# Two-layer graph attention over 4096 nodes with a guarded general path

A Trainium2 kernel in raw Bass, and a series of changes to it. Each change is traced through the code, then its result is given.

Five engine programs run in one `nc.Block` and are ordered only by explicit semaphores; a `Chain` makes its engine wait for the completion of each chained instruction. Layer 0 works through `UNITS`: sign masks are produced into four ring slots, PE multiplies them with values split into three BF16 parts and accumulates in PSUM, and DVE sums the parts and closes the rows. Layer 1 takes runs of four 128-row tiles; PE accumulates each tile in the bank pair `2 * t` and `2 * t + 1`, and DVE evacuates it in `take_tile`. Meanwhile `search_piece` scans the adjacency and the values, `sum_up` condenses the findings into `seen`, and SP turns them through DRAM into `seen_row`. `decide` then sets `flag`, and every engine that runs a general program branches into it only when `flag` is 1.

## The inputs

The reference program's inputs, by name, type and shape:

~~~text
x: float32 [4096, 128]
adj: int32 [4096, 4096]
L0_gnn_W: float32 [128, 128]
L0_gnn_a: float32 [1, 4, 64]
L1_gnn_a: float32 [256, 1]
~~~

## The kernel

This version passes the check below. Parts that the changes do not touch are left out, as marked.

~~~python
import concourse.bass as bass
from concourse import mybir
from contextlib import ExitStack
F32, BF16, FP8, I32, U8 = (mybir.dt.float32, mybir.dt.bfloat16, mybir.dt.float8e4, mybir.dt.int32, mybir.dt.uint8)
ALU = mybir.AluOpType
ACT = mybir.ActivationFunctionType
AXX = mybir.AxisListType.X
P = 128
SLOPE = 0.2
NEG_INF = 9.0e15
EPS = 1e-7
MAX_NORM = 1.0 - 0.001
LN_EPS = 1e-5
BANK = 512
PARTS = 3
TWO = 0x40
TWOS_NEGATIVE = 0xC0C0C0C0 - (1 << 32)
NOT_ONE = 0xC7C7C7C7 - (1 << 32)
LARGEST_SCORE = 60.0
LARGEST_VALUE = 1.0e5
class Chain:
    def __init__(self, engine, semaphore, before=0):
        self.engine, self.semaphore, self.before, self.count = engine, semaphore, before, 0
    def __call__(self, instruction):
        self.count += 1
        instruction.then_inc(self.semaphore, 1)
        self.engine.wait_ge(self.semaphore, self.before + self.count)
def two_layer_gat(nc, x, adj, W, a0, a1, out):
    N, F = x.shape
    H, D = a0.shape[1], a0.shape[2] // 2
    T = N // P
    TT = T // 2
    x_rows = x.rearrange("(t p k) f -> p t k f", p=P, k=2)
    out_rows = out.rearrange("(t p k) f -> p t k f", p=P, k=2)
    adj_rows = adj.rearrange("(t p k) j -> t k p j", p=P, k=2)
    CHUNK_TILES = [4, 8, 8, 8, 4]
    NC = len(CHUNK_TILES)
    CHUNK_AT = [sum(CHUNK_TILES[:c]) for c in range(NC)]
    UNIT = 4096
    WORDS = UNIT // 4
    JUS = [UNIT // (n * P) for n in CHUNK_TILES]
    UHS = [T // ju for ju in JUS]
    UNITS = [(c, h, g) for c in range(NC) for h in range(H) for g in range(UHS[c])]
    FIRST_UNIT = [sum(H * n for n in UHS[:c]) for c in range(NC)]
    U = len(UNITS)
    SLOTS = 4
# ... lines 47 to 49 left out
    LONG_ACT = "AAAVAAAAVAAAVAAAAVAAAVAAAAVAAAVA"
    LONG_DIRECT = "DDDDDDDDDD-D--------D-----------"
    ACT_CODE = "AAVAAVAAVAAVAVAA" + 3 * LONG_ACT + "AAVAVAAVAVAVAVAV"
    DIRECT_CODE = "DDDD-DD-D-DD----" + 3 * LONG_DIRECT + "DDDDDDDDDD-D----"
    ON_ACT = [who == "A" for who in ACT_CODE]
    DIRECT = [how == "D" for how in DIRECT_CODE]
    assert len(ON_ACT) == len(DIRECT) == U
    CTMAX = max(CHUNK_TILES)
    CMAX = CTMAX * P
    TURN = 2 * P
    LATE_MASKS = 16768
    RT = 4
    R = RT * P
    NR = T // RT
    GT = 8
    NG = T // GT
    EARLY_TILES, MIDDLE_TILES = (0, 20), (20, 28)
    LATE_TILES = (28, T)
    score_rows = nc.dram_tensor("score_rows", (2 * H, N), F32, kind="Internal").ap()
    score_rows1 = nc.dram_tensor("score_rows1", (2, N), F32, kind="Internal").ap()
    values_kept = nc.dram_tensor("values_kept", (P, T, F), F32, kind="Internal").ap()
    adj_small = nc.dram_tensor("adj_small", (N, N), FP8, kind="Internal").ap()
    masks_kept = nc.dram_tensor("masks_kept", (NR, P, TT, R // 2), I32, kind="Internal").ap()
    seen_kept = nc.dram_tensor("seen_kept", (P, 1), F32, kind="Internal").ap()
    ctx = ExitStack()
    with ctx:
        def sb(name, shape, dt=F32, where=ctx):
            return where.enter_context(nc.sbuf_tensor(name, shape, dt))
        def sem(name):
            return ctx.enter_context(nc.semaphore(name))
        def sems(*names):
            return [sem(n) for n in names]
        def one(ap):
            return ap.rearrange("p a b -> p (a b)")
        def flat(ap):
            return ap.rearrange("p t f -> p (t f)")
        def over(ap, tiles, width):
            return ap.rearrange("p (t o) -> p t o", o=1).broadcast_to([P, tiles, width])
        ident = sb("ident", [P, P])
        ones = sb("ones", [P, P])
        feat = sb("feat", [P, T, F])
        a1_spread = sb("a1_spread", [P, 2, F])
        scores = sb("scores", [P, T, 2 * H])
        factors = sb("factors", [P, H, T, 2])
        mean_values = sb("mean_values", [P, F])
        mean_values1 = sb("mean_values1", [P, F])
        var = sb("var", [P, T])
        dots = sb("dots", [P, 2, T])
        inv_std = sb("inv_std", [P, T])
        ratio = sb("ratio", [P, T])
        scores1 = sb("scores1", [P, T, 2])
        factors1 = sb("factors1", [P, 1, T, 2])
        weights1 = sb("weights1", [P, 4, T])
        small = sb("small", [P, 8, RT])
        stats = sb("stats", [P, CTMAX, 8])
        mean_var = sb("mean_var", [P, CTMAX, 2])
        inverse = sb("inverse", [P, 2, H, CTMAX])
        seen = sb("seen", [P, 8])
        seen_row = sb("seen_row", [1, P])
        flag = sb("flag", [1, 1], I32)
        bank = [ctx.enter_context(nc.psum_tensor(f"bank{i}", [P, BANK], F32)) for i in range(8)]
        layer0 = ExitStack()
        moving = sb("moving", [P, H, T, W0], BF16, layer0)
        raw_masks = sb("raw_masks", [P, T * CMAX], FP8, layer0)
        masks = sb("masks", [P, T * CMAX + 384], FP8, layer0)
        ring = sb("ring", [P, SLOTS, 2, UNIT], FP8, layer0)
        s_rows = sb("s_rows", [P, 2, CMAX], F32, layer0)
        evac = sb("evac", [P, H, CTMAX, 2, K0], F32, layer0)
        mixed = sb("mixed", [P, H, CTMAX, K0], F32, layer0)
        attended = sb("attended", [P, CTMAX, F], F32, layer0)
        work = sb("work", [P, T * K0], F32, layer0)
        part = sb("part", [P, T * K0], F32, layer0)
        weights = sb("weights", [P, 3, H, T], F32, layer0)
        neg_d = sb("neg_d", [P, H, T], F32, layer0)
# ... lines 124 to 188 left out
        def act_count(u):
            return sum(ON_ACT[:u])
        def direct_count(u):
            return sum(DIRECT[:u])
        def is_last(u):
            c, h, g = UNITS[u]
            return g == UHS[c] - 1
        def open_count(u):
            return sum(not is_last(v) for v in range(u))
        def pairs_before(c, h):
            return sum(H * n // 2 for n in CHUNK_TILES[:c]) + h * CHUNK_TILES[c] // 2
        def groups_cleaned(c):
            return sum(UHS[:c])
        def turns_before(c):
            return sum(n * P // TURN for n in CHUNK_TILES[:c])
        def wait_unit_done(engine, u):
            if u < 0:
                return
            c, h, g = UNITS[u]
            if is_last(u):
                engine.wait_ge(acc_ready, pairs_before(c, h) + CHUNK_TILES[c] // 2)
            else:
                engine.wait_ge(unit_done, open_count(u + 1))
        def wait_raw(engine, c):
            for n in range(turns_before(c), turns_before(c + 1)):
                engine.wait_ge(raw_in[n % 4], 16 * (n // 4 + 1))
        def wait_small_adj(engine, n):
            engine.wait_ge(small_adj_in[n % 8], 16 * (n // 8 + 1))
        def wait_s(engine, c, h):
            k = H * c + h
            engine.wait_ge(s_in[k % 2], 16 * (k // 2 + 1))
        def of_tile(ap, j, rows, lo, hi):
            return ap.rearrange("p (t i k) -> p t k i", k=2, i=rows)[:, j // 2, j % 2, lo:hi]
        def chunk_masks(c):
            at = LATE_MASKS if c == NC - 1 else 0
            return masks[:, at:at + T * CHUNK_TILES[c] * P]
        def chunk_raw(c):
            at = T * CMAX // 2 if c == NC - 1 else 0
            return raw_masks[:, at:at + T * CHUNK_TILES[c] * P]
        def chunk_tiles(c):
            return slice(CHUNK_AT[c], CHUNK_AT[c] + CHUNK_TILES[c])
        def slot_halves(u):
            return ring[:, u % SLOTS, 0, :], ring[:, u % SLOTS, 1, :]
        def moving1_part(g, b, q):
            return moving1[:, g * GT:(g + 1) * GT, (b * PARTS + q) * K1:(b * PARTS + q + 1) * K1]
        def shrink_adj(pool, n):
            pool.dma_start(adj_small[n * P:(n + 1) * P, :], adj_rows[n // 2, n % 2, :, :])\
                .then_inc(small_adj_in[n % 8], 16)
# ... lines 237 to 272 left out
        def keep_masks(sp, c):
            sp.wait_ge(mask_ready, groups_cleaned(c + 1))
            halves = CHUNK_TILES[c] // RT
            src = chunk_masks(c).bitcast(I32).rearrange("p (t i) -> p t i", t=TT)
            for k in range(halves):
                sp.dma_start(masks_kept[CHUNK_AT[c] // RT + k, :, :, :], src[:, :, k * R // 2:(k + 1) * R // 2])\
                    .then_inc(kept, 16)
        def keep_rows1(sp, lo, hi):
            with nc.allow_non_contiguous_dma(reason="scores of one tile lie across partitions"):
                for k in range(2):
                    dst = score_rows1[k, lo * P:hi * P].rearrange("(t p) -> p t", p=P)
                    sp.dma_start(dst, scores1[:, lo:hi, k]).then_inc(rows1_out, 16)
        ROWS1 = [(0, 4), (4, EARLY_TILES[1]), MIDDLE_TILES, LATE_TILES]
        def load_run(sp, e):
            y = e % 2
            if e == 0:
                wait_unit_done(sp, FIRST_UNIT[NC - 1] + 3 * UHS[NC - 1] - 1)
            elif e == 1:
                sp.wait_ge(acc_ready, pairs_before(NC - 1, H))
            else:
                sp.wait_ge(tile_ready, RT * (e - 1))
            sp.wait_ge(kept, 16 * (e + 1))
            if e >= 2:
# ... lines 296 to 298 left out
        def load_s1(sp, e):
            y = e % 2
            if e >= 2:
                sp.wait_ge(signs1_ready, NG * (e - 1))
                sp.wait_ge(s_run_in[y], 16 * (e // 2))
            batch = next(k for k, (lo, hi) in enumerate(ROWS1) if (e + 1) * RT <= hi)
            sp.wait_ge(rows1_out, 32 * (batch + 1))
            sp.dma_start(s_rows1[y], score_rows1[1:2, e * R:(e + 1) * R].broadcast_to([P, R])).then_inc(s_run_in[y], 16)
        PIECES = T + 4
        PIECES_OF_RUN = [0, 7, 7, 7, 8, 7, 0, 0]
        assert sum(PIECES_OF_RUN) == PIECES
        buffers = [ap[:, 0:WORDS] for ap in (part, work)]
        def load_piece(sp, k):
            y = k % 2
            if k >= 2:
                sp.wait_ge(piece_seen, k - 1)
                sp.wait_ge(piece_in[y], 16 * (k // 2))
            src = adj_small[k * P:(k + 1) * P, :].bitcast(F32) if k < T else \
                values_kept[:, (k - T) * T // 4:(k - T + 1) * T // 4, :].rearrange("p t f -> p (t f)")
            sp.dma_start(buffers[y], src).then_inc(piece_in[y], 16)
        CLOSES = [(e, 0, RT) for e in range(NR - 1)] + [(NR - 1, 0, 2), (NR - 1, 2, 1), (NR - 1, 3, 1)]
        def store(sp, q):
            e, t, n = CLOSES[q]
            y = q % 2
            sp.wait_ge(result_ready, q + 1)
            if q >= 2:
                sp.wait_ge(stored[y], 16 * (q // 2))
            if n > 1:
                at = (e * RT + t) // 2
                sp.dma_start(out_rows[:, at:at + n // 2, :, :], result[:, y, 0:n, :].rearrange("p (t k) f -> p t k f", k=2))\
                    .then_inc(stored[y], 16)
            else:
                at = e * RT + t
                sp.dma_start(out_rows[:, at // 2, at % 2, :], result[:, y, 0, :]).then_inc(stored[y], 16)
        def fast_sync(sp):
# ... lines 334 to 370 left out
            sp.wait_ge(scores1_ready, 3)
            keep_rows1(sp, *ROWS1[3])
            sp.wait_ge(moving1_ready, NG)
            k = 0
            for e in range(NR):
                if e + 1 < NR and e >= 1:
                    load_run(sp, e + 1)
                    load_s1(sp, e + 1)
                for _ in range(PIECES_OF_RUN[e]):
                    load_piece(sp, k)
                    k += 1
                if e >= 1:
                    store(sp, e - 1)
                if k == PIECES and PIECES_OF_RUN[e]:
                    sp.wait_ge(seen_ready, 1)
                    sp.dma_start(seen_kept, seen[:, 0:1]).then_inc(seen_out, 16)
                    sp.wait_ge(seen_out, 16)
                    sp.dma_start(seen_row[:, :], seen_kept.rearrange("p o -> o p")).then_inc(seen_in, 16)
                    sp.wait_ge(seen_in, 16)
            for q in range(NR - 1, len(CLOSES)):
                store(sp, q)
            for y in range(2):
                sp.wait_ge(stored[y], 16 * len(CLOSES[y::2]))
        def fast_pe(pe):
            pe.wait_ge(small_in, 48)
            pe.wait_ge(ones_ready, 1)
            pe.matmul(bank[4][:, 0:2 * F], ones[0:1, :], a_row, start=True, stop=True)
            pe.matmul(bank[5][:, 0:2 * F], ones[0:1, :], a1_row, start=True, stop=True).then_inc(a_spread, 1)
            pe.wait_ge(ident_ready, 1)
            def turn_x(n):
                if n % 2 == 0:
                    pe.wait_ge(x_in[n // 2], 16)
                if n >= 2:
                    pe.wait_ge(T_copied, n - 1)
                for t in range(4 * n, 4 * n + 4):
                    last = pe.transpose(bank[n % 2][:, (t % 4) * P:(t % 4 + 1) * P], feat[:, t, :], ident[:, :])
                last.then_inc(x_turned, 1)
            def project(n):
                if n % 2 == 0:
                    pe.wait_ge(T_copied, n // 2 + 1)
                if n >= 2:
                    pe.wait_ge(taken, n - 1)
                for t in range(2 * n, 2 * n + 2):
                    at = (t % 2) * (F + 2 * H)
                    last = pe.matmul(bank[2 + n % 2][:, at:at + F + 2 * H], featT[:, t * P:(t + 1) * P], proj,
                                     start=True, stop=True)
                last.then_inc(projected, 1)
            turn_x(0)
# ... lines 419 to 433 left out
            for u in range(U):
                if u == FIRST_UNIT[NC - 1] + 2 * UHS[NC - 1]:
                    pe.wait_ge(prepared, 1)
                    pe.wait_ge(acc_taken, pairs_before(NC - 1, 0))
                    for t in range(*EARLY_TILES):
                        last = pe.matmul(bank[7][:, 0:F], ratio[:, t:t + 1].broadcast_to([P, P]), feat[:, t, :],
# ... lines 440 to 445 left out
        def pe_unit(pe, u):
            c, h, g = UNITS[u]
            ct, ju, rows = CHUNK_TILES[c], JUS[c], CHUNK_TILES[c] * P
            if c == 0 and g == 0:
                pe.wait_ge(moving_ready, h + 1)
                if h == H - 1:
                    pe.wait_ge(mean_taken, 1)
# ... lines 453 to 478 left out
        def attend(pe, e, t, j):
            y = e % 2
            for b, run in enumerate((above_run, below_run)):
                last = pe.matmul(bank[2 * t + b][:, 0:PARTS * K1], of_tile(run[y][:, :], j, R, t * P, (t + 1) * P),
                                 moving1[:, j, b * PARTS * K1:(b + 1) * PARTS * K1],
                                 start=(j == 0), stop=(j == T - 1), skip_group_check=True)
            return last
        def first_run(pe):
            for g in range(NG):
                pe.wait_ge(group_ready, g + 1)
                pe.wait_ge(moving1_ready, g + 1)
                if g == NG - 1:
                    pe.wait_ge(prepared, 3)
# ... lines 492 to 498 left out
                for t in range(RT):
                    if g == 0:
                        pe.wait_ge(acc_taken, pairs_before(NC - 1, H) - (0 if t == 3 else 2))
                    for j in range(g * GT, (g + 1) * GT):
                        last = attend(pe, 0, t, j)
                    if g == NG - 1:
                        last.then_inc(tile_ready, 1)
        def later_run(pe, e):
            for t in range(RT):
                pe.wait_ge(pair_taken, (e - 1) * RT + t + 1)
                for j in range(T):
                    if t == 0 and j % GT == 0:
                        pe.wait_ge(group_ready, e * NG + j // GT + 1)
                    last = attend(pe, e, t, j)
                last.then_inc(tile_ready, 1)
        def round_parts(act, asked, given, before, q, targets, sources):
            for b in range(2):
                act.wait_ge(asked, before + 2 * q + b + 1)
                act.activation(targets[b], sources[b], ACT.Copy).then_inc(given, 1)
        def act_unit(act, u):
            c, h, g = UNITS[u]
            if g == 0:
                wait_s(act, c, h)
            if not ON_ACT[u]:
                return
            wait_unit_done(act, u - SLOTS)
            below = slot_halves(u)[1]
            rows, ju = CHUNK_TILES[c] * P, JUS[c]
            for k in range(ju):
                last = act.activation(of_tile(below, k, rows, 0, rows), s_rows[:, (H * c + h) % 2, 0:rows], ACT.Sign,
                                      bias=scores[:, g * ju + k, h:h + 1], saturate=False)
            last.then_inc(signs_ready, 1)
        def elu_exp(act, c):
            n = CHUNK_TILES[c]
            act.wait_ge(weighed, WEIGH * (c + 1))
            if c == 0:
                act.wait_ge(moving_ready, H)
            if c >= NC - 2:
                act.wait_ge(moving1_ready, (1, 3)[c - (NC - 2)])
            act.activation(exp_rows[:, 0:n, :], attended[:, 0:n, :], ACT.Exp).then_inc(elu_given, 1)
        def round_head(act, h, q):
            round_parts(act, cast_asked, cast_given, 4 * h, q, [columns[:, h, :, b, q, :] for b in range(2)], sides)
        def round_group(act, g, q):
            round_parts(act, cast1_asked, cast1_given, 4 * g, q, [moving1_part(g, b, q) for b in range(2)], sides1)
        def act_roots(act, n, lo, hi):
            act.wait_ge(roots_asked, n)
            act.activation(rows_of[:, 2:4, lo:hi], rows_of[:, 0:2, lo:hi], ACT.Sqrt).then_inc(roots_given, 1)
        def act_logs(act, n, lo, hi):
            act.wait_ge(logs_asked, n)
            act.activation(rows_of[:, 8:10, lo:hi], rows_of[:, 8:10, lo:hi], ACT.Ln).then_inc(logs_given, 1)
        def act_exps(act, n, lo, hi):
            act.wait_ge(scores1_ready, n)
            act.activation(weights1[:, 0, lo:hi], scores1[:, lo:hi, 0], ACT.Exp)
            act.activation(weights1[:, 1, lo:hi], scores1[:, lo:hi, 0], ACT.Exp, scale=SLOPE).then_inc(exp1_given, 1)
            act.wait_ge(factors1_asked, n)
            act.activation(factors1[:, 0, lo:hi, :], factors1[:, 0, lo:hi, :], ACT.Exp).then_inc(factors1_given, 1)
        def signs(act, e, g):
            y = e % 2
            if g == 0:
                act.wait_ge(s_run_in[y], 16 * (e // 2 + 1))
                if e == 0:
                    wait_unit_done(act, FIRST_UNIT[NC - 1] + 2 * UHS[NC - 1] - 1)
                elif e == 1:
                    act.wait_ge(acc_ready, pairs_before(NC - 1, H))
                else:
                    act.wait_ge(tile_ready, RT * (e - 1))
            for j in range(g * GT, (g + 1) * GT):
                if e == 0 and j == EARLY_TILES[1]:
# ... lines 567 to 572 left out
        def close_func(act, q, n):
            tiles = CLOSES[q][2]
            raw2, raw, scratch, norm, gain, big, root = (small[:, k, 0:tiles] for k in range(7))
            to, frm, func = ((raw, norm, ACT.Sqrt), (gain, scratch, ACT.Tanh), (root, raw2, ACT.Sqrt))[n]
            act.wait_ge(func_asked, q * 3 + n + 1)
            act.activation(to, frm, func).then_inc(func_given, 1)
# ... lines 579 to 644 left out
        def newton_root(step, root, square, scratch):
            e = step.engine
            step(e.tensor_scalar(root, root, 1e-30, None, ALU.max))
            step(e.reciprocal(scratch, root))
            step(e.tensor_tensor(scratch, scratch, square, ALU.mult))
            step(e.tensor_tensor(root, root, scratch, ALU.add))
            step(e.tensor_scalar(root, root, 0.5, None, ALU.mult))
        dve_small = sem("dve_small")
        small_steps = Chain(None, dve_small)
        def split_head(dve, h, stage):
            before = 4 * h
            targets = [columns[:, h, :, b, :, :] for b in range(2)]
            if stage == 0:
                if h == 0:
                    dve.wait_ge(weights_given, 1)
                else:
                    dve.wait_ge(moving_ready, h)
                for b in range(2):
                    weight = weights[:, b, h, :].rearrange("p (t o) -> p t o", o=1)
                    dve.tensor_tensor(sides[b][:, :, 0:D], values[:, :, h * D:(h + 1) * D],
                                      weight.broadcast_to([P, T, D]), ALU.mult)
                    dve.tensor_copy(sides[b][:, :, D:K0], weight).then_inc(cast_asked, 1)
            elif stage == 1:
                for b in range(2):
                    dve.wait_ge(cast_given, before + b + 1)
                    dve.tensor_tensor(sides[b], sides[b], targets[b][:, :, 0, :], ALU.subtract).then_inc(cast_asked, 1)
            else:
                for b in range(2):
                    dve.wait_ge(cast_given, before + 2 + b + 1)
                    last = dve.tensor_tensor(targets[b][:, :, 2, :], sides[b], targets[b][:, :, 1, :], ALU.subtract)
                last.then_inc(moving_ready, 1)
        def split_group(dve, g, stage):
            js = slice(g * GT, (g + 1) * GT)
            if stage == 0:
                if g > 0:
                    dve.wait_ge(moving1_ready, g)
                dve.wait_ge(closed, CLOSE * (3, 4, 4, 5)[g])
                for b in range(2):
                    dve.tensor_tensor(sides1[b][:, :, 0:F], feat[:, js, :], over(weights1[:, 2 + b, js], GT, F), ALU.mult)
                    dve.tensor_copy(sides1[b][:, :, F:K1], weights1[:, b, js].rearrange("p (t o) -> p t o", o=1))\
                        .then_inc(cast1_asked, 1)
            elif stage == 1:
                for b in range(2):
                    dve.wait_ge(cast1_given, 4 * g + b + 1)
                    dve.tensor_tensor(sides1[b], sides1[b], moving1_part(g, b, 0), ALU.subtract).then_inc(cast1_asked, 1)
            else:
                for b in range(2):
                    dve.wait_ge(cast1_given, 4 * g + 2 + b + 1)
                    last = dve.tensor_tensor(moving1_part(g, b, 2), sides1[b], moving1_part(g, b, 1), ALU.subtract)
                last.then_inc(moving1_ready, 1)
        def clean_masks(dve, c, g):
            if g == 0:
                wait_raw(dve, c)
                if c > 0:
                    dve.wait_ge(kept, 16 * CHUNK_AT[c] // RT)
                    dve.wait_ge(unit_ready, FIRST_UNIT[c])
                    wait_unit_done(dve, max(u for u in range(FIRST_UNIT[c]) if DIRECT[u]))
                if c == 1:
                    dve.wait_ge(values_out, 16)
# ... lines 704 to 734 left out
        def take_head(dve, c, h):
            for b in range(CHUNK_TILES[c] // 2):
                pair = pairs_before(c, h) + b
                dve.wait_ge(acc_ready, pair + 1)
                parts = bank[pair % 8][:, 0:2 * W0].rearrange("p (m q k) -> p m k q", q=PARTS, k=K0)
                dve.tensor_reduce(evac[:, h, 2 * b:2 * b + 2, :, :].rearrange("p t b k -> p (t b) k"), parts, axis=AXX,
                                  op=ALU.add).then_inc(acc_taken, 1)
        WEIGH = 8
# ... lines 743 to 765 left out
        CLOSE = 9
        def close_rows(dve, source, rows, base, piece, done):
            n = rows.stop - rows.start
            mine = exp_rows[:, 0:n, :]
            if piece == 0:
                dve.scalar_tensor_tensor(out=flat(mine), in0=flat(mine), scalar=1.0, in1=flat(feat[:, rows, :]),
                                         op0=ALU.min, op1=ALU.add).then_inc(done, 1)
                dve.wait_ge(done, base + 1)
                dve.scalar_tensor_tensor(out=flat(mine), in0=flat(source), scalar=0.0, in1=flat(mine),
                                         op0=ALU.max, op1=ALU.add).then_inc(done, 1)
            elif piece == 1:
                dve.wait_ge(done, base + 2)
# ... lines 778 to 789 left out
            else:
# ... lines 791 to 794 left out
                dve.wait_ge(done, base + 6 + 2 * k)
                dve.reduce_sum(dots[:, k, rows], mine, axis=AXX).then_inc(done, 1)
        def close_chunk(dve, c, piece):
            if piece == 0:
                dve.wait_ge(elu_given, c + 1)
            n = CHUNK_TILES[c]
            close_rows(dve, attended[:, 0:n, :], chunk_tiles(c), CLOSE * c, piece, closed)
        def prepare(step, lo, hi, piece, asked, given):
# ... lines 803 to 807 left out
            if piece == 0:
                step(e.tensor_scalar(row(0), var[:, lo:hi], LN_EPS, None, ALU.add))
                e.tensor_scalar(row(1), var[:, lo:hi], float(F), None, ALU.mult).then_inc(asked[0], 1)
            elif piece == 1:
                e.wait_ge(*given[0])
# ... lines 813 to 825 left out
            else:
# ... lines 827 to 834 left out
                e.tensor_tensor(scores1[:, lo:hi, 0], dots[:, 1, lo:hi], own, ALU.mult)
                e.tensor_tensor(scores1[:, lo:hi, 1], dots[:, 0, lo:hi], own, ALU.mult).then_inc(asked[2], 1)
        def prepare_tiles(dve, n, tiles, piece):
            lo, hi = tiles
            small_steps.engine = dve
            step = small_steps
            if piece < 3:
                if piece == 0:
                    dve.wait_ge(closed, CLOSE * next(c for c in range(NC) if CHUNK_AT[c] + CHUNK_TILES[c] >= hi) + CLOSE)
                    if n == 1:
                        dve.wait_ge(moving_ready, H)
                prepare(step, lo, hi, piece, (roots_asked, logs_asked, scores1_ready),
                        ((roots_given, n), (logs_given, n)))
# ... lines 848 to 860 left out
        def split_masks(dve, e, g):
            y = e % 2
            if g == 0:
                dve.wait_ge(mask_in[y], 16 * (e // 2 + 1))
            n = GT * R // 4
            above, below = (run[y][:, :].bitcast(I32)[:, g * n:(g + 1) * n] for run in (above_run, below_run))
            dve.wait_ge(signs1_ready, e * NG + g + 1)
            dve.scalar_tensor_tensor(out=below, in0=below, scalar=1, in1=above, op0=ALU.logical_shift_right,
                                     op1=ALU.bitwise_and).then_inc(below1_ready, 1)
            dve.wait_ge(below1_ready, e * NG + g + 1)
            dve.tensor_tensor(above, above, below, ALU.bitwise_xor).then_inc(group_ready, 1)
        def take_tile(dve, e, t):
            dve.wait_ge(tile_ready, e * RT + t + 1)
            for b in range(2):
                parts = bank[2 * t + b][:, 0:PARTS * K1].rearrange("p (q k) -> p k q", q=PARTS)
                last = dve.tensor_reduce(evac1[:, t, b, :], parts, axis=AXX, op=ALU.add)
            last.then_inc(pair_taken, 1)
# ... lines 878 to 899 left out
        def close_run(dve, step, v, rows, target, piece, asked, given, done):
# ... lines 901 to 912 left out
            elif piece == 2:
# ... lines 914 to 932 left out
                step(last)
                dve.tensor_scalar(raw2, mean_var[:, 0:n, 1], LN_EPS, None, ALU.add).then_inc(asked, 1)
            else:
                dve.wait_ge(*given(2))
# ... lines 937 to 941 left out
                last.then_inc(done, 1)
        run_steps = Chain(None, close_done)
        def close_piece(dve, q, piece):
            e, lo, n = CLOSES[q]
            y = q % 2
            run_steps.engine = dve
            if piece == 0 and q >= 1:
                dve.wait_ge(result_ready, q)
            if piece == 2 and q >= 2:
                dve.wait_ge(stored[y], 16 * (q // 2))
            close_run(dve, run_steps, attended1[:, lo:lo + n, :], slice(e * RT + lo, e * RT + lo + n),
                      result[:, y, 0:n, :], piece, func_asked, lambda k: (func_given, q * 3 + k + 1), result_ready)
        def search_piece(dve, k):
            y = k % 2
            dve.wait_ge(piece_in[y], 16 * (k // 2 + 1))
            if k < T:
                if k > 0:
                    dve.wait_ge(piece_seen, k)
                dve.scalar_tensor_tensor(out=wrong, in0=buffers[y].bitcast(I32), scalar=NOT_ONE, in1=wrong,
                                         op0=ALU.bitwise_and, op1=ALU.bitwise_or).then_inc(piece_seen, 1)
            else:
                dve.tensor_reduce(seen[:, 2 + k - T:3 + k - T], buffers[y], axis=AXX, op=ALU.max,
                                  apply_absolute_value=True).then_inc(piece_seen, 1)
        def sum_up(dve):
            step = small_steps
            dve.wait_ge(piece_seen, PIECES)
            step(dve.tensor_reduce(seen[:, 6:7], scores[:, :, :].rearrange("p t k -> p (t k)"), axis=AXX, op=ALU.max,
                                   apply_absolute_value=True))
            step(dve.tensor_reduce(seen[:, 7:8], scores1[:, :, :].rearrange("p t k -> p (t k)"), axis=AXX, op=ALU.max,
                                   apply_absolute_value=True))
            step(dve.tensor_scalar(seen[:, 2:6], seen[:, 2:6], LARGEST_SCORE / LARGEST_VALUE, None, ALU.mult))
            step(dve.tensor_reduce(seen[:, 1:2], seen[:, 2:8], axis=AXX, op=ALU.max))
            step(dve.tensor_scalar(wrong, wrong, 0, None, ALU.not_equal))
            step(dve.tensor_reduce(seen[:, 2:3], wrong, axis=AXX, op=ALU.max))
            step(dve.tensor_scalar(seen[:, 2:3], seen[:, 2:3], 2.0 * LARGEST_SCORE, None, ALU.mult))
            dve.tensor_tensor(seen[:, 0:1], seen[:, 1:2], seen[:, 2:3], ALU.max).then_inc(seen_ready, 1)
        def decide(dve):
            step = small_steps
            dve.wait_ge(seen_in, 16)
            step(dve.tensor_reduce(seen[0:1, 1:2], seen_row[:, :], axis=AXX, op=ALU.max))
            dve.tensor_scalar(flag[0:1, 0:1], seen[0:1, 1:2], LARGEST_SCORE, None, ALU.is_gt).then_inc(flag_ready, 1)
        def fast_dve(dve):
            small_steps.engine = dve
            step = small_steps
            dve.wait_ge(a_spread, 1)
            w_heads = proj[:, 0:F].rearrange("p (h d) -> p h d", h=H)
            a_heads = bank[4][:, 0:2 * F].rearrange("p (h k d) -> p h k d", h=H, k=2)
            for k in range(2):
                step(dve.tensor_tensor(wa[:, k, :, :], w_heads, a_heads[:, :, k, :], ALU.mult))
            step(dve.reduce_sum(proj[:, F:F + H], wa[:, 1, :, :], axis=AXX))
            dve.reduce_sum(proj[:, F + H:F + 2 * H], wa[:, 0, :, :], axis=AXX).then_inc(proj_ready, 1)
            dve.tensor_copy(a1_spread[:, :, :].rearrange("p k f -> p (k f)"), bank[5][:, 0:2 * F]).then_inc(a1_taken, 1)
            for n in range(T // 2):
                two = bank[2 + n % 2][:, 0:2 * (F + 2 * H)].rearrange("p (t k) -> p t k", t=2)
                dve.wait_ge(projected, n + 1)
                dve.tensor_copy(values[:, 2 * n:2 * n + 2, :], two[:, :, 0:F])
                dve.tensor_copy(scores[:, 2 * n:2 * n + 2, :], two[:, :, F:F + 2 * H]).then_inc(taken, 1)
            dve.wait_ge(taken, T // 2)
            d_of, s_of = (scores[:, :, k * H:(k + 1) * H].rearrange("p t h -> p h t") for k in range(2))
            dve.tensor_scalar(factors[:, :, :, 0], s_of, 1.0 - SLOPE, 0.0, ALU.mult, ALU.min)
            dve.tensor_scalar(factors[:, :, :, 1], s_of, SLOPE - 1.0, 0.0, ALU.mult, ALU.min).then_inc(factors_asked, 1)
            step(dve.tensor_scalar(neg_d[:, :, :], d_of, -1.0, None, ALU.mult))
            for h in range(2):
                for stage in range(3):
                    split_head(dve, h, stage)
            dve.wait_ge(factors_given, 1)
            step(dve.tensor_scalar(factors[:, :, :, 0], factors[:, :, :, 0], -1.0, None, ALU.mult))
            dve.wait_ge(mean_ready, 1)
            dve.tensor_scalar(mean_values[:, :], bank[7][:, 0:F], 1.0 / N, None, ALU.mult).then_inc(mean_taken, 1)
            if not ON_ACT[0]:
                dve_compare(dve, 0)
            clean_masks(dve, 0, 0)
            for u in range(U):
# ... lines 1015 to 1042 left out
                if c == 4 and i == 10:
                    dve.wait_ge(mean1_ready, 1)
                    dve.tensor_scalar(mean_values1[:, :], bank[7][:, 0:F], 1.0 / N, None, ALU.mult).then_inc(mean1_taken, 1)
                if u + 1 < U and UNITS[u + 1][0] > c:
                    clean_masks(dve, c + 1, 0)
# ... lines 1048 to 1051 left out
            split_group(dve, 2, 1)
            take_head(dve, NC - 1, H - 1)
            weigh(dve, NC - 1)
            step(dve.memset(wrong, 0))
            split_masks(dve, 0, 2)
            split_group(dve, 2, 2)
            for piece in range(5):
                close_chunk(dve, NC - 1, piece)
            for piece in range(4):
                prepare_tiles(dve, 3, LATE_TILES, piece)
            split_group(dve, 3, 0)
            split_group(dve, 3, 1)
            split_masks(dve, 0, 3)
            split_group(dve, 3, 2)
            for g in range(NG):
                split_masks(dve, 1, g)
            dve.wait_ge(mean1_ready, 2)
            dve.wait_ge(tile_ready, 1)
            for half in range(2):
                here = slice(half * F // 2, (half + 1) * F // 2)
                step(dve.scalar_tensor_tensor(out=mean_values1[:, here], in0=bank[half][:, PARTS * K1:PARTS * K1 + F // 2],
                                              scalar=1.0 / N, in1=mean_values1[:, here], op0=ALU.mult, op1=ALU.add))
            k = 0
            for q, (e, lo, n) in enumerate(CLOSES):
                for t in range(lo, lo + n):
                    take_tile(dve, e, t)
                weigh_run(dve, q)
                for piece in range(4):
                    close_piece(dve, q, piece)
                    if q + 2 < NR:
                        split_masks(dve, q + 2, piece)
                if q + 1 < NR:
                    for _ in range(PIECES_OF_RUN[q + 1]):
# ... lines 1085 to 1101 left out
        B = N // BANK
# ... lines 1103 to 1114 left out
        G_CHUNKS = T // CTMAX
        def general_rows_sync(sp, layer):
            with sp.Fori(0, TT) as it:
                for k in range(2):
                    sp.wait_ge(g_adj_used[layer], it * 2 + (k + 1))
                    sp.dma_start(g_adj[:, :], adj_rows[bass.ds(it, 1), k, :, :].rearrange("o p j -> (o p) j"))\
                        .then_inc(g_adj_in[layer], 16)
        def general_sync(sp):
# ... lines 1123 to 1128 left out
            with nc.allow_non_contiguous_dma(reason="scores of one tile lie across partitions"):
                sp.dma_start(score_rows1[0, :].rearrange("(t p) -> p t", p=P), scores1[:, :, 0]).then_inc(g_rows_out, 16)
            sp.wait_ge(g_rows_out, 16)
            sp.dma_start(g_d_rows[:, 0:1, :], score_rows1[0:1, :].rearrange("(o h) n -> o h n", o=1)
# ... lines 1133 to 1143 left out
        def general_rows_pe(pe, layer):
            heads, width = g_heads[layer], g_width[layer]
            turned, turned_out = g_turned[layer], g_turned_out[layer]
            with pe.Fori(0, T) as it:
                for h in range(heads):
                    q = it * heads + h
                    pe.wait_ge(g_expd[layer], q + 1)
                    def turn(n):
                        for k in range(4):
                            j = 4 * n + k
                            last = pe.transpose(bank[n % 2][:, k * P:(k + 1) * P], g_e[:, j * P:(j + 1) * P], ident[:, :])
                        last.then_inc(turned, 1)
                    turn(0)
                    for n in range(B):
# ... lines 1158 to 1167 left out
        def general_pe(pe):
            pe.wait_ge(g_loaded[0], 32)
            general_rows_pe(pe, 0)
            pe.wait_ge(g_values1_ready, 1)
            general_rows_pe(pe, 1)
        def general_rows_act(act, layer):
            heads = g_heads[layer]
            with act.Fori(0, T) as it:
                for h in range(heads):
                    act.wait_ge(g_masked[layer], it * heads + (h + 1))
                    act.activation(g_e[:, :], g_e[:, :], ACT.Exp, bias=g_rowwise[:, 1:2], accum_out=g_rowwise[:, 2:3])\
                        .then_inc(g_expd[layer], 1)
# ... lines 1180 to 1195 left out
        def general_rows_dve(dve, layer, s_of):
# ... lines 1197 to 1201 left out
            with dve.Fori(0, T) as it:
                dve.wait_ge(g_adj_in[layer], it * 16 + 16)
                dve.tensor_scalar(split_order(g_keep[:, :]), row_order, 0.0, None, ALU.is_gt).then_inc(chain, 1)
                dve.tensor_scalar(split_order(g_away[:, :]), row_order, 0.0, -NEG_INF, ALU.is_le, ALU.mult)\
                    .then_inc(adj_used, 1)
                for h in range(heads):
                    q = it * heads + h
                    c = it * (5 * heads + 1) + 5 * h + 1
                    dve.wait_ge(chain, c)
                    dve.tensor_scalar(g_e[:, :], g_d_rows[:, h, :], s_of(it, h), None, ALU.add).then_inc(chain, 1)
                    dve.wait_ge(chain, c + 1)
                    dve.scalar_tensor_tensor(out=g_e[:, :], in0=g_e[:, :], scalar=SLOPE, in1=g_e[:, :],
                                             op0=ALU.mult, op1=ALU.max).then_inc(chain, 1)
                    dve.wait_ge(chain, c + 2)
                    dve.tensor_tensor(g_e[:, :], g_e[:, :], g_keep[:, :], ALU.mult).then_inc(chain, 1)
# ... lines 1217 to 1219 left out
                    dve.wait_ge(chain, c + 4)
                    dve.reduce_max(g_rowwise[:, 0:1], g_e[:, :], axis=AXX).then_inc(chain, 1)
                    dve.wait_ge(chain, c + 5)
                    dve.tensor_scalar(g_rowwise[:, 1:2], g_rowwise[:, 0:1], -1.0, None, ALU.mult)\
# ... lines 1224 to 1231 left out
                    dve.tensor_scalar(one(g_summed[:, bass.ds(it, 1), h * width:(h + 1) * width]), bank[2][:, 0:width],
                                      g_rowwise[:, 3:4], None, ALU.mult).then_inc(given, 1)
            dve.wait_ge(given, T * heads)
        def general_dve(dve):
# ... lines 1236 to 1239 left out
            for c in range(G_CHUNKS):
                rows = slice(c * CTMAX, (c + 1) * CTMAX)
                if c > 0:
                    dve.wait_ge(g_closed, CLOSE * c)
                dve.sem_inc(g_elu_asked, 1)
                dve.wait_ge(g_elu_given, c + 1)
                for piece in range(5):
                    close_rows(dve, g_summed[:, rows, :], rows, CLOSE * c, piece, g_closed)
            dve.wait_ge(g_closed, CLOSE * G_CHUNKS)
            for piece in range(3):
                prepare(step, 0, T, piece, g_prepare_asked, ((g_prepare_given[0], 1), (g_prepare_given[1], 1)))
# ... lines 1251 to 1264 left out
        def flagged(engine):
            engine.wait_ge(flag_ready, 1)
            return engine.If(engine.value_load(flag[0:1, 0:1], min_val=0, max_val=1) > 0)
        with nc.Block() as block:
            @block.gpsimd
            def _(pool):
                fast_pool(pool)
            @block.sync
            def _(sp):
                fast_sync(sp)
                with flagged(sp):
                    general_sync(sp)
            @block.tensor
            def _(pe):
                fast_pe(pe)
                with flagged(pe):
                    general_pe(pe)
            @block.scalar
            def _(act):
                fast_act(act)
                with flagged(act):
                    general_act(act)
            @block.vector
            def _(dve):
                fast_dve(dve)
                with flagged(dve):
                    general_dve(dve)
_INS = ['x', 'adj', 'L0_gnn_W', 'L0_gnn_a', 'L1_gnn_a']
_OUTS = [((4096, 128), 'float32')]
def kernel(**inputs):
# ... lines 1295 to 1300 left out
    for name in _INS:
        a = _np.ascontiguousarray(inputs[name])
        arrays[f"in_{name}_dram"] = a
        args.append(nc.dram_tensor(f"in_{name}_dram", a.shape, _mybir.dt.from_np(a.dtype), kind="ExternalInput").ap())
    for i, (shape, dtype) in enumerate(_OUTS):
        dt = _mybir.dt.from_np(_np.dtype(dtype))
        args.append(nc.dram_tensor(f"out_{i}_dram", shape, dt, kind="ExternalOutput").ap())
# ... lines 1308 to 1311 left out
~~~

## The check

Each version is built for the chip and then run in the instruction-level simulator with its race detector on. The run must end, and the outputs must be finite and agree with the reference within bounds. A version can fail by a data race (a PSUM bank conflict among them), a semaphore race, a deadlock, NaN or inf, wrong values, a read of memory that it has not written, or a refusal by the build. The simulator fills memory that was never written with NaN and refuses most reads of bytes that still belong to an earlier tile.

## Change 1, to the kernel above

~~~diff
--- before.py
+++ after.py
@@ -17,6 +17,7 @@
 TWOS_NEGATIVE = 0xC0C0C0C0 - (1 << 32)
 NOT_ONE = 0xC7C7C7C7 - (1 << 32)
 LARGEST_SCORE = 60.0
+LARGEST_SCORE1 = 75.0
 LARGEST_VALUE = 1.0e5
 class Chain:
     def __init__(self, engine, semaphore, before=0):
@@ -70,7 +71,7 @@
     values_kept = nc.dram_tensor("values_kept", (P, T, F), F32, kind="Internal").ap()
     adj_small = nc.dram_tensor("adj_small", (N, N), FP8, kind="Internal").ap()
     masks_kept = nc.dram_tensor("masks_kept", (NR, P, TT, R // 2), I32, kind="Internal").ap()
-    seen_kept = nc.dram_tensor("seen_kept", (P, 1), F32, kind="Internal").ap()
+    seen_kept = nc.dram_tensor("seen_kept", (P, 4), F32, kind="Internal").ap()
     ctx = ExitStack()
     with ctx:
         def sb(name, shape, dt=F32, where=ctx):
@@ -104,8 +105,8 @@
         stats = sb("stats", [P, CTMAX, 8])
         mean_var = sb("mean_var", [P, CTMAX, 2])
         inverse = sb("inverse", [P, 2, H, CTMAX])
-        seen = sb("seen", [P, 8])
-        seen_row = sb("seen_row", [1, P])
+        seen = sb("seen", [P, 10])
+        seen_row = sb("seen_row", [1, 4, P])
         flag = sb("flag", [1, 1], I32)
         bank = [ctx.enter_context(nc.psum_tensor(f"bank{i}", [P, BANK], F32)) for i in range(8)]
         layer0 = ExitStack()
@@ -383,9 +384,10 @@
                     store(sp, e - 1)
                 if k == PIECES and PIECES_OF_RUN[e]:
                     sp.wait_ge(seen_ready, 1)
-                    sp.dma_start(seen_kept, seen[:, 0:1]).then_inc(seen_out, 16)
+                    sp.dma_start(seen_kept, seen[:, 0:4]).then_inc(seen_out, 16)
                     sp.wait_ge(seen_out, 16)
-                    sp.dma_start(seen_row[:, :], seen_kept.rearrange("p o -> o p")).then_inc(seen_in, 16)
+                    with nc.allow_non_contiguous_dma(reason="512 numbers turned on the way"):
+                        sp.dma_start(seen_row[:, :, :], seen_kept.rearrange("(o p) k -> o k p", o=1)).then_inc(seen_in, 16)
                     sp.wait_ge(seen_in, 16)
             for q in range(NR - 1, len(CLOSES)):
                 store(sp, q)
@@ -960,7 +962,7 @@
                 dve.scalar_tensor_tensor(out=wrong, in0=buffers[y].bitcast(I32), scalar=NOT_ONE, in1=wrong,
                                          op0=ALU.bitwise_and, op1=ALU.bitwise_or).then_inc(piece_seen, 1)
             else:
-                dve.tensor_reduce(seen[:, 2 + k - T:3 + k - T], buffers[y], axis=AXX, op=ALU.max,
+                dve.tensor_reduce(seen[:, 4 + k - T:5 + k - T], buffers[y], axis=AXX, op=ALU.max,
                                   apply_absolute_value=True).then_inc(piece_seen, 1)
         def sum_up(dve):
             step = small_steps
@@ -978,8 +980,11 @@
         def decide(dve):
             step = small_steps
             dve.wait_ge(seen_in, 16)
-            step(dve.tensor_reduce(seen[0:1, 1:2], seen_row[:, :], axis=AXX, op=ALU.max))
-            dve.tensor_scalar(flag[0:1, 0:1], seen[0:1, 1:2], LARGEST_SCORE, None, ALU.is_gt).then_inc(flag_ready, 1)
+            top = seen[0:1, 4:8]
+            step(dve.tensor_reduce(top, seen_row[:, :, :], axis=AXX, op=ALU.max))
+            step(dve.tensor_tensor(seen[0:1, 6:7], seen[0:1, 6:7], seen[0:1, 7:8], ALU.min))
+            step(dve.tensor_reduce(seen[0:1, 8:9], seen[0:1, 4:7], axis=AXX, op=ALU.max))
+            dve.tensor_scalar(flag[0:1, 0:1], seen[0:1, 8:9], LARGEST_SCORE1, None, ALU.is_gt).then_inc(flag_ready, 1)
         def fast_dve(dve):
             small_steps.engine = dve
             step = small_steps
~~~

The change widens `seen`, `seen_kept` and `seen_row`, moves the value maxima of `search_piece` to `seen[:, 4:8]`, and makes `decide` combine four columns against `LARGEST_SCORE1`, leaving `sum_up` as printed. Two things are to be checked: whether the transposed read of `seen_kept` fills `seen_row` in the order `decide` reduces, and whether every column of `seen` that `sum_up` reads holds its intended, already written value.

`seen_kept.rearrange("(o p) k -> o k p", o=1)` has the shape [1, 4, P], the same as `seen_row`, so element [0, k, p] is column k of partition p. `sp.wait_ge(seen_out, 16)` stands between the write of `seen_kept` and this read. `decide` reduces along the last axis into the four columns `seen[0:1, 4:8]`, so the order of the turned read is right.

`PIECES` is `T + 4`, so k - T in `search_piece` runs from 0 to 3, and the four maxima now land in columns 4 to 7. `sum_up` begins by writing columns 6 and 7, which overwrites the last two of them. Its third instruction then scales `seen[:, 2:6]` in place.

Of the columns 2 to 5 which that instruction reads, `search_piece` has filled 4 and 5. Column 2 is written only later, from `wrong`, and column 3 has lost its writer. The scaling therefore reads unwritten bytes of `seen`. The DMA of `seen[:, 0:4]` would carry column 3 as well, but it waits for `seen_ready`, which the last instruction of `sum_up` raises, so the scaling comes first.

Verdict: it reads memory that it has not written, or goes out of bounds.

Result: the version read memory that it had not written, or went out of bounds.

~~~text
RuntimeError: Attempt to read data for sbuf tensor seen (id: 25) accessed memory that's partially uninitialized
~~~

## Change 2, to the kernel above

~~~diff
--- before.py
+++ after.py
@@ -17,6 +17,7 @@
 TWOS_NEGATIVE = 0xC0C0C0C0 - (1 << 32)
 NOT_ONE = 0xC7C7C7C7 - (1 << 32)
 LARGEST_SCORE = 60.0
+LARGEST_SCORE1 = 75.0
 LARGEST_VALUE = 1.0e5
 class Chain:
     def __init__(self, engine, semaphore, before=0):
@@ -70,7 +71,7 @@
     values_kept = nc.dram_tensor("values_kept", (P, T, F), F32, kind="Internal").ap()
     adj_small = nc.dram_tensor("adj_small", (N, N), FP8, kind="Internal").ap()
     masks_kept = nc.dram_tensor("masks_kept", (NR, P, TT, R // 2), I32, kind="Internal").ap()
-    seen_kept = nc.dram_tensor("seen_kept", (P, 1), F32, kind="Internal").ap()
+    seen_kept = nc.dram_tensor("seen_kept", (P, 4), F32, kind="Internal").ap()
     ctx = ExitStack()
     with ctx:
         def sb(name, shape, dt=F32, where=ctx):
@@ -104,8 +105,8 @@
         stats = sb("stats", [P, CTMAX, 8])
         mean_var = sb("mean_var", [P, CTMAX, 2])
         inverse = sb("inverse", [P, 2, H, CTMAX])
-        seen = sb("seen", [P, 8])
-        seen_row = sb("seen_row", [1, P])
+        seen = sb("seen", [P, 10])
+        seen_row = sb("seen_row", [1, 4, P])
         flag = sb("flag", [1, 1], I32)
         bank = [ctx.enter_context(nc.psum_tensor(f"bank{i}", [P, BANK], F32)) for i in range(8)]
         layer0 = ExitStack()
@@ -383,9 +384,10 @@
                     store(sp, e - 1)
                 if k == PIECES and PIECES_OF_RUN[e]:
                     sp.wait_ge(seen_ready, 1)
-                    sp.dma_start(seen_kept, seen[:, 0:1]).then_inc(seen_out, 16)
+                    sp.dma_start(seen_kept, seen[:, 0:4]).then_inc(seen_out, 16)
                     sp.wait_ge(seen_out, 16)
-                    sp.dma_start(seen_row[:, :], seen_kept.rearrange("p o -> o p")).then_inc(seen_in, 16)
+                    with nc.allow_non_contiguous_dma(reason="512 numbers turned on the way"):
+                        sp.dma_start(seen_row[:, :, :], seen_kept.rearrange("(o p) k -> o k p", o=1)).then_inc(seen_in, 16)
                     sp.wait_ge(seen_in, 16)
             for q in range(NR - 1, len(CLOSES)):
                 store(sp, q)
@@ -960,26 +962,31 @@
                 dve.scalar_tensor_tensor(out=wrong, in0=buffers[y].bitcast(I32), scalar=NOT_ONE, in1=wrong,
                                          op0=ALU.bitwise_and, op1=ALU.bitwise_or).then_inc(piece_seen, 1)
             else:
-                dve.tensor_reduce(seen[:, 2 + k - T:3 + k - T], buffers[y], axis=AXX, op=ALU.max,
+                dve.tensor_reduce(seen[:, 4 + k - T:5 + k - T], buffers[y], axis=AXX, op=ALU.max,
                                   apply_absolute_value=True).then_inc(piece_seen, 1)
         def sum_up(dve):
             step = small_steps
             dve.wait_ge(piece_seen, PIECES)
-            step(dve.tensor_reduce(seen[:, 6:7], scores[:, :, :].rearrange("p t k -> p (t k)"), axis=AXX, op=ALU.max,
-                                   apply_absolute_value=True))
-            step(dve.tensor_reduce(seen[:, 7:8], scores1[:, :, :].rearrange("p t k -> p (t k)"), axis=AXX, op=ALU.max,
-                                   apply_absolute_value=True))
-            step(dve.tensor_scalar(seen[:, 2:6], seen[:, 2:6], LARGEST_SCORE / LARGEST_VALUE, None, ALU.mult))
-            step(dve.tensor_reduce(seen[:, 1:2], seen[:, 2:8], axis=AXX, op=ALU.max))
+            dve.tensor_reduce(seen[:, 8:9], scores[:, :, :].rearrange("p t k -> p (t k)"), axis=AXX, op=ALU.max,
+                              apply_absolute_value=True)
+            dve.tensor_reduce(seen[:, 1:2], scores1[:, :, 0], axis=AXX, op=ALU.max)
+            dve.tensor_reduce(seen[:, 2:3], scores1[:, :, 0], axis=AXX, op=ALU.min)
+            step(dve.tensor_reduce(seen[:, 3:4], scores1[:, :, 1], axis=AXX, op=ALU.max))
+            dve.tensor_scalar(seen[:, 2:3], seen[:, 2:3], -1.0, None, ALU.mult)
+            dve.tensor_scalar(seen[:, 8:9], seen[:, 8:9], LARGEST_SCORE1 / LARGEST_SCORE, None, ALU.mult)
+            dve.tensor_scalar(seen[:, 4:8], seen[:, 4:8], LARGEST_SCORE1 / LARGEST_VALUE, None, ALU.mult)
             step(dve.tensor_scalar(wrong, wrong, 0, None, ALU.not_equal))
-            step(dve.tensor_reduce(seen[:, 2:3], wrong, axis=AXX, op=ALU.max))
-            step(dve.tensor_scalar(seen[:, 2:3], seen[:, 2:3], 2.0 * LARGEST_SCORE, None, ALU.mult))
-            dve.tensor_tensor(seen[:, 0:1], seen[:, 1:2], seen[:, 2:3], ALU.max).then_inc(seen_ready, 1)
+            step(dve.tensor_reduce(seen[:, 9:10], wrong, axis=AXX, op=ALU.max))
+            step(dve.tensor_scalar(seen[:, 9:10], seen[:, 9:10], 2.0 * LARGEST_SCORE1, None, ALU.mult))
+            dve.tensor_reduce(seen[:, 0:1], seen[:, 4:10], axis=AXX, op=ALU.max).then_inc(seen_ready, 1)
         def decide(dve):
             step = small_steps
             dve.wait_ge(seen_in, 16)
-            step(dve.tensor_reduce(seen[0:1, 1:2], seen_row[:, :], axis=AXX, op=ALU.max))
-            dve.tensor_scalar(flag[0:1, 0:1], seen[0:1, 1:2], LARGEST_SCORE, None, ALU.is_gt).then_inc(flag_ready, 1)
+            top = seen[0:1, 4:8]
+            step(dve.tensor_reduce(top, seen_row[:, :, :], axis=AXX, op=ALU.max))
+            step(dve.tensor_tensor(seen[0:1, 6:7], seen[0:1, 6:7], seen[0:1, 7:8], ALU.min))
+            step(dve.tensor_reduce(seen[0:1, 8:9], seen[0:1, 4:7], axis=AXX, op=ALU.max))
+            dve.tensor_scalar(flag[0:1, 0:1], seen[0:1, 8:9], LARGEST_SCORE1, None, ALU.is_gt).then_inc(flag_ready, 1)
         def fast_dve(dve):
             small_steps.engine = dve
             step = small_steps
@@ -1066,7 +1073,6 @@
             for g in range(NG):
                 split_masks(dve, 1, g)
             dve.wait_ge(mean1_ready, 2)
-            dve.wait_ge(tile_ready, 1)
             for half in range(2):
                 here = slice(half * F // 2, (half + 1) * F // 2)
                 step(dve.scalar_tensor_tensor(out=mean_values1[:, here], in0=bank[half][:, PARTS * K1:PARTS * K1 + F // 2],
~~~

The change splits the score check into four columns of `seen`, rewrites `sum_up` and `decide` around `LARGEST_SCORE1`, and drops the wait on `tile_ready` before `mean_values1` is updated. Two things are to be checked: whether the instructions of `sum_up` issued without `step` are complete before their results are read, and whether `mean1_ready` alone keeps PE out of `bank[0]` and `bank[1]` during that update.

In `sum_up` the reductions into columns 8, 1 and 2 carry no `step`, but the fourth, into column 3, does. DVE's queue is strict FIFO, and the Trainium skill's VectorE page says that a semaphore wait removes the stale read between two DVE ops. The in-place scalings follow that wait, and three chained instructions stand between them and the final reduction of `seen[:, 4:10]`. This place holds.

In `first_run`, `attend` writes columns 0 to 386 of `bank[2 * t + b]`, so tile 0 uses `bank[0]` and `bank[1]`. In the last group `pe.wait_ge(prepared, 3)`, which the late part of the mean needs, stands ahead of the `t` loop. That loop raises only `tile_ready`, after tile 0's sixteen matmuls, so `mean1_ready` at 2 says nothing of them.

DVE itself releases these matmuls through `split_masks(dve, 0, 3)` and `split_group(dve, 3, 2)`. The four `split_masks(dve, 1, g)` that follow wait on `mask_in` and `signs1_ready`, whose producers wait for layer 0's `acc_ready`. DVE then reads `bank[0]` from column 387 while PE may still write it. Disjoint columns do not help: by the PSUM page any two engines that access one bank and quadrant at the same time collide.

Verdict: it fails with a data race.

Result: the version failed with a data race.

~~~text
PsumBankConflict: PSUM bank conflict (core 0): DVE READ(bank0) and the earlier PE WRITE(bank0) both use PSUM bank 0, partitions 0-31, and nothing orders them: the earlier instruction is PE instruction #8549 and engine DVE is only synchronized with PE instructions through #8534. Two engines may not access one 2048-byte PSUM bank within the same 32-partition quadrant at the same time, reads included and whether or not their bytes overlap (here partitions 0-127 on PE and 0-127 on DVE): the bank is one single-ported RAM per partition and the hardware does not arbitrate. On trn2 the NEFF runs to completion and NRT reports TRAINIUM_NC_ERROR_TYPE_PSUM_COLLISION (NRT_EXEC_COMPLETED_WITH_ERR, code 1004), a colliding read can return corrupted data and a colliding Activation or DVE write is mostly dropped; measured for every pairing of a PE write, an Activation read or write and a DVE read or write in one block, clean across quadrants and across banks. Order the two with a semaphore wait, or put them on different banks. (neuron-cc's scheduler fences such pairs, in a pass concourse does not run; Tile serializes the accesses to each PSUM bank.)
[cut]
~~~

## Change 3, to the kernel above

~~~diff
--- before.py
+++ after.py
@@ -17,6 +17,7 @@
 TWOS_NEGATIVE = 0xC0C0C0C0 - (1 << 32)
 NOT_ONE = 0xC7C7C7C7 - (1 << 32)
 LARGEST_SCORE = 60.0
+LARGEST_SCORE1 = 75.0
 LARGEST_VALUE = 1.0e5
 class Chain:
     def __init__(self, engine, semaphore, before=0):
@@ -70,7 +71,7 @@
     values_kept = nc.dram_tensor("values_kept", (P, T, F), F32, kind="Internal").ap()
     adj_small = nc.dram_tensor("adj_small", (N, N), FP8, kind="Internal").ap()
     masks_kept = nc.dram_tensor("masks_kept", (NR, P, TT, R // 2), I32, kind="Internal").ap()
-    seen_kept = nc.dram_tensor("seen_kept", (P, 1), F32, kind="Internal").ap()
+    seen_kept = nc.dram_tensor("seen_kept", (P, 4), F32, kind="Internal").ap()
     ctx = ExitStack()
     with ctx:
         def sb(name, shape, dt=F32, where=ctx):
@@ -104,8 +105,8 @@
         stats = sb("stats", [P, CTMAX, 8])
         mean_var = sb("mean_var", [P, CTMAX, 2])
         inverse = sb("inverse", [P, 2, H, CTMAX])
-        seen = sb("seen", [P, 8])
-        seen_row = sb("seen_row", [1, P])
+        seen = sb("seen", [P, 10])
+        seen_row = sb("seen_row", [1, 4, P])
         flag = sb("flag", [1, 1], I32)
         bank = [ctx.enter_context(nc.psum_tensor(f"bank{i}", [P, BANK], F32)) for i in range(8)]
         layer0 = ExitStack()
@@ -383,9 +384,10 @@
                     store(sp, e - 1)
                 if k == PIECES and PIECES_OF_RUN[e]:
                     sp.wait_ge(seen_ready, 1)
-                    sp.dma_start(seen_kept, seen[:, 0:1]).then_inc(seen_out, 16)
+                    sp.dma_start(seen_kept, seen[:, 0:4]).then_inc(seen_out, 16)
                     sp.wait_ge(seen_out, 16)
-                    sp.dma_start(seen_row[:, :], seen_kept.rearrange("p o -> o p")).then_inc(seen_in, 16)
+                    with nc.allow_non_contiguous_dma(reason="512 numbers turned on the way"):
+                        sp.dma_start(seen_row[:, :, :], seen_kept.rearrange("(o p) k -> o k p", o=1)).then_inc(seen_in, 16)
                     sp.wait_ge(seen_in, 16)
             for q in range(NR - 1, len(CLOSES)):
                 store(sp, q)
@@ -960,26 +962,31 @@
                 dve.scalar_tensor_tensor(out=wrong, in0=buffers[y].bitcast(I32), scalar=NOT_ONE, in1=wrong,
                                          op0=ALU.bitwise_and, op1=ALU.bitwise_or).then_inc(piece_seen, 1)
             else:
-                dve.tensor_reduce(seen[:, 2 + k - T:3 + k - T], buffers[y], axis=AXX, op=ALU.max,
+                dve.tensor_reduce(seen[:, 4 + k - T:5 + k - T], buffers[y], axis=AXX, op=ALU.max,
                                   apply_absolute_value=True).then_inc(piece_seen, 1)
         def sum_up(dve):
             step = small_steps
             dve.wait_ge(piece_seen, PIECES)
-            step(dve.tensor_reduce(seen[:, 6:7], scores[:, :, :].rearrange("p t k -> p (t k)"), axis=AXX, op=ALU.max,
-                                   apply_absolute_value=True))
-            step(dve.tensor_reduce(seen[:, 7:8], scores1[:, :, :].rearrange("p t k -> p (t k)"), axis=AXX, op=ALU.max,
-                                   apply_absolute_value=True))
-            step(dve.tensor_scalar(seen[:, 2:6], seen[:, 2:6], LARGEST_SCORE / LARGEST_VALUE, None, ALU.mult))
-            step(dve.tensor_reduce(seen[:, 1:2], seen[:, 2:8], axis=AXX, op=ALU.max))
+            dve.tensor_reduce(seen[:, 8:9], scores[:, :, :].rearrange("p t k -> p (t k)"), axis=AXX, op=ALU.max,
+                              apply_absolute_value=True)
+            dve.tensor_reduce(seen[:, 1:2], scores1[:, :, 0], axis=AXX, op=ALU.max)
+            dve.tensor_reduce(seen[:, 2:3], scores1[:, :, 0], axis=AXX, op=ALU.min)
+            step(dve.tensor_reduce(seen[:, 3:4], scores1[:, :, 1], axis=AXX, op=ALU.max))
+            dve.tensor_scalar(seen[:, 2:3], seen[:, 2:3], -1.0, None, ALU.mult)
+            dve.tensor_scalar(seen[:, 8:9], seen[:, 8:9], LARGEST_SCORE1 / LARGEST_SCORE, None, ALU.mult)
+            dve.tensor_scalar(seen[:, 4:8], seen[:, 4:8], LARGEST_SCORE1 / LARGEST_VALUE, None, ALU.mult)
             step(dve.tensor_scalar(wrong, wrong, 0, None, ALU.not_equal))
-            step(dve.tensor_reduce(seen[:, 2:3], wrong, axis=AXX, op=ALU.max))
-            step(dve.tensor_scalar(seen[:, 2:3], seen[:, 2:3], 2.0 * LARGEST_SCORE, None, ALU.mult))
-            dve.tensor_tensor(seen[:, 0:1], seen[:, 1:2], seen[:, 2:3], ALU.max).then_inc(seen_ready, 1)
+            step(dve.tensor_reduce(seen[:, 9:10], wrong, axis=AXX, op=ALU.max))
+            step(dve.tensor_scalar(seen[:, 9:10], seen[:, 9:10], 2.0 * LARGEST_SCORE1, None, ALU.mult))
+            dve.tensor_reduce(seen[:, 0:1], seen[:, 4:10], axis=AXX, op=ALU.max).then_inc(seen_ready, 1)
         def decide(dve):
             step = small_steps
             dve.wait_ge(seen_in, 16)
-            step(dve.tensor_reduce(seen[0:1, 1:2], seen_row[:, :], axis=AXX, op=ALU.max))
-            dve.tensor_scalar(flag[0:1, 0:1], seen[0:1, 1:2], LARGEST_SCORE, None, ALU.is_gt).then_inc(flag_ready, 1)
+            top = seen[0:1, 4:8]
+            step(dve.tensor_reduce(top, seen_row[:, :, :], axis=AXX, op=ALU.max))
+            step(dve.tensor_tensor(seen[0:1, 6:7], seen[0:1, 6:7], seen[0:1, 7:8], ALU.min))
+            step(dve.tensor_reduce(seen[0:1, 8:9], seen[0:1, 4:7], axis=AXX, op=ALU.max))
+            dve.tensor_scalar(flag[0:1, 0:1], seen[0:1, 8:9], LARGEST_SCORE1, None, ALU.is_gt).then_inc(flag_ready, 1)
         def fast_dve(dve):
             small_steps.engine = dve
             step = small_steps
~~~

The change sends four columns of `seen` through `seen_kept` to `seen_row`, and rewrites `sum_up` and `decide` to bound the layer-1 scores separately against `LARGEST_SCORE1`. Two things are to be checked: whether each unchained write to `seen` in `sum_up` is complete before DVE or the DMA reads it, and whether `seen_row` receives the columns in the order in which `decide` reduces them.

`sum_up` first waits for `piece_seen` at `PIECES`, so columns 4 to 7 are written. Reductions into columns 8, 1 and 2 follow unchained, then a chained one into column 3. DVE's queue is strict FIFO, and the wait behind that fourth reduction precedes the in-place scalings of columns 2, 8 and 4 to 7. Three chained instructions, the last two filling column 9, separate these from the reduction of `seen[:, 4:10]` into column 0. That last instruction raises `seen_ready`, for which SP waits before its DMA reads columns 0 to 3, so all four are complete.

The DMA into `seen_row` waits for `seen_out` at 16 and places column k of partition p at [0, k, p]. `decide` waits for `seen_in`, then reduces the last axis into `seen[0:1, 4:8]`: column 4 is the combined bound, 5 the maximum, 6 the negated minimum, 7 the second score's maximum. Each later instruction is chained to its predecessor.

Layer-0 scores are scaled by 75/60 and values by 75/100000, layer-1 scores enter unscaled, and a wrong adjacency word gives 150. Data within the earlier bounds therefore stays at or below `LARGEST_SCORE1`, and `flag` remains 0.

Verdict: it passes the check.

Result: the version passed the check.
